# A change to a kernel

A Trainium2 kernel in raw Bass. Each change is traced through the code before it is run; then its result is given, and at the end why.

## The inputs

From the reference program:

~~~python
kernel_name = 'mk_audio_tower_d1_tok_audfeat256_r4_088b6a'
~~~

The reference program's inputs, by name, type and shape:

~~~text
x: float32 [16, 4, 375]
L0_tok_conv_w: float32 [9, 4, 4, 3]
L0_tok_conv_b: float32 [9, 4]
L0_tok_bn_gamma: float32 [9, 4]
L0_tok_bn_beta: float32 [9, 4]
L0_tok_bn_mean: float32 [9, 4]
L0_tok_bn_var: float32 [9, 4]
L0_tok_out_w: float32 [64, 4, 1]
L0_tok_out_b: float32 [64]
L0_attn_ln_gamma: float32 [64]
L0_attn_ln_beta: float32 [64]
L0_attn_W_qkv: float32 [768, 64]
L0_attn_W_gate: float32 [256, 64]
L0_attn_b_gate: float32 [256]
L0_attn_W_final: float32 [64, 256]
L0_attn_b_final: float32 [64]
L0_ffn_weight: float32 [1, 8, 64, 64]
L0_ffn_proj_w: float32 [8, 64]
L0_ffn_proj_b: float32 [8]
L0_ffn_scale: float32 [1, 1, 64]
~~~

## The kernel

This version passes the check below. Parts that the changes do not touch are left out, as marked.

~~~python
from contextlib import ExitStack
import concourse.bass as bass
from concourse import mybir
F32 = mybir.dt.float32
F16 = mybir.dt.float16
ALU = mybir.AluOpType
ACT = mybir.ActivationFunctionType
AX = mybir.AxisListType
B, CH, N = 16, 4, 375
BLOCKS, TAPS = 9, 3
C = 64
HEADS, D = 8, 32
INNER = HEADS * D
TP, TT = 125, 3
TPAD = TP + 1
HG = 2
E, PATTERNS = 8, 256
PAIRS = C // 2
LOOKS = PAIRS // 2
EPS = 1e-5
SCALE = float(D) ** -0.5
BASE = 256.0
ROUND = 1.5 * 2.0 ** 23
BC = B * CH
CUT = 188
GROUPS = HG * TT
NEG = -1
PLAN = [
    [["tokT", "R3", "look0"], ["q0", "k0", "sum"]],
    [["q1", "k1"], ["final", "look1", "look2"]],
    [["gate0", "look3"], ["gate1", "look4", "v01"]],
    [["v2", "look5", "R0", "look6"], ["sgnT", "look7", "look8"]],
    [["look9", "R1", "look10"], ["logit", "look11", "look12"]],
    [["one0", "look13", "R2"], ["one1", "look14", "look15"]],
]
STAGE = {"tokT": "P", "q0": "P", "q1": "P", "k0": "P", "k1": "P", "gate0": "P", "gate1": "P",
         "v01": "P", "v2": "P", "final": "F", "sgnT": "F", "logit": "F", "one0": "F", "one1": "F",
         "R0": "X", "R1": "X", "R2": "X", "R3": "Y", "sum": "Y"}
STAGE.update({f"look{i}": "X" for i in range(LOOKS)})
FREED_BY_ACT = {"gate0", "gate1", "sgnT", "one0", "one1", "v01", "v2"}
def uses_of(stages):
    return [n for g in PLAN for h in g for n in h if STAGE[n] in stages and n[0] != "R"]
class Ring:
    def __init__(self, stages, used, by_act, by_dve, even, before):
        self.names, self.used, self.by_act, self.by_dve, self.even = uses_of(stages), used, by_act, by_dve, even
        self.before = before
    def bank(self, name):
        return (self.names.index(name) + self.even) % 2
    def filled(self, name):
        return self.used + self.names.index(name) + 1
    def freed(self, name):
        i = self.names.index(name)
        act = name in FREED_BY_ACT
        n = sum((x in FREED_BY_ACT) == act for x in self.names[:i + 1])
        return (self.by_act if act else self.by_dve) + n
# ... lines 56 to 69 left out
        later = self.before[self.before.index(p) + 1:]
        n = sum((x in FREED_BY_ACT) == act for x in later)
        return act, (self.by_act if act else self.by_dve) - n
def build(nc, x, conv_w, conv_p, out_w, ln_g, ln_b, w_in, gate_b, w_fin, fin_b, experts, proj_w, proj_b,
          scale, c_ident, c_sel, c_sum, c_pat, c_score, c_bias, out):
    with ExitStack() as ctx:
        def sb(name, shape, dt=F32):
            return ctx.enter_context(nc.sbuf_tensor(name, shape, dt))
        def psum(name, shape, dt=F32):
            return ctx.enter_context(nc.psum_tensor(name, shape, dt))
        def sem(name):
            return ctx.enter_context(nc.semaphore(name))
        scores = psum("scores", [128, 2, 2, 512])
        attend = psum("attend", [128, 512])
        packed = psum("packed", [128, 512])
        work = psum("work", [128, 2, 512])
# ... lines 86 to 116 left out
        H = sb("H", [TP, B, TT, C])
# ... lines 118 to 121 left out
        table = sb("table", [128, 2, PAIRS * C], F16)
# ... lines 123 to 127 left out
        stack = [sb(f"stack{i}", [128, 2, 4, HG, N], F16) for i in range(2)]
        vv = [sb(f"vv{i}", [TP, TT, INNER]) for i in range(2)]
        gate = [sb(f"gate{i}", [128, HG, N]) for i in range(2)]
        mx = sb("mx", [TP, 2, 4])
        probs = sb("probs", [TP, 2, 4, N])
        rs = sb("rs", [TP, 2, 4])
        ri = sb("ri", [TP, 2, 4])
        vn = sb("vn", [TP, 2, 4, D])
        att = sb("att", [128, HG, N])
        x3 = [sb(f"x3_{i}", [TP, TT, C]) for i in range(2)]
        c3 = sb("c3", [TP, TT, C])
        q3 = sb("q3", [TP, TT, C])
        z3 = sb("z3", [TP, TT, C])
        st3 = sb("st3", [TP, 4, TT])
        zsg = sb("zsg", [TP, 2, TT, 2, C], F16)
        zxT = [sb(f"zxT{i}", [128, 2, N], F16) for i in range(2)]
        bits = sb("bits", [E, N], F16)
        onehot = [sb(f"onehot{i}", [128, 2, N], F16) for i in range(2)]
        prod = sb("prod", [128, 8, N], F16)
        pk = sb("pk", [128, N])
        dig = sb("dig", [TP, TT, PAIRS])
        yy = sb("yy", [TP, TT, PAIRS, 2])
        yo = sb("yo", [TP, TT, C])
        ld_conv, ld_x, ld_ow, ld_ex, ld_w, ld_c = (sem(n) for n in ("ld_conv", "ld_x", "ld_ow", "ld_ex", "ld_w", "ld_c"))
        consts_set = sem("consts_set")
        ones_set = sem("ones_set")
        bn_ready = sem("bn_ready")
        conv_done = sem("conv_done")
        relu_lo, relu_hi = sem("relu_lo"), sem("relu_hi")
        shifted = sem("shifted")
# ... lines 158 to 164 left out
        work_full, work_act, work_dve = sem("work_full"), sem("work_act"), sem("work_dve")
        zn_ready, pool_link, dve_link = sem("zn_ready"), sem("pool_link"), sem("dve_link")
        high_ready, stacked = sem("high_ready"), sem("stacked")
        scored, max_ready, exp_done = sem("scored"), sem("max_ready"), sem("exp_done")
        sum_inverse, v_ready, av_done, gated = sem("sum_inverse"), sem("v_ready"), sem("av_done"), sem("gated")
# ... lines 170 to 176 left out
        STEPS = B + 3
        LOOP0, LOOP1 = 4, 14
        def stages(s):
            on = {"P": 0 <= s + 1 < B, "F": 0 <= s - 1 < B, "X": 0 <= s - 2 < B, "Y": 0 <= s - 3 < B}
            return "".join(k for k in on if on[k])
# ... lines 182 to 184 left out
        def run_steps(eng, step):
            used = by_act = by_dve = 0
            before = []
            s = -1
            while s < STEPS:
                st = stages(s)
                names = uses_of(st)
                if s == LOOP0:
                    turns = (LOOP1 - LOOP0) // 2
                    with eng.Fori(0, turns) as j:
                        for k in range(2):
                            ring = Ring(st, j * (2 * len(full)) + (used + k * len(full)),
                                        j * (2 * per_act) + (by_act + k * per_act),
                                        j * (2 * per_dve) + (by_dve + k * per_dve),
                                        (used + k * len(full)) % 2, before[-2:] if k == 0 else names[-2:])
                            step(j * 2 + (s + k), (s + k) % 2, st + "A", ring)
                    used, by_act, by_dve = (used + 2 * turns * len(full), by_act + 2 * turns * per_act,
                                            by_dve + 2 * turns * per_dve)
                    s = LOOP1
                else:
                    step(s, s % 2, st + ("A" if 0 <= s < B else ""),
                         Ring(st, used, by_act, by_dve, used % 2, before[-2:]))
                    used += len(names)
                    by_act += sum(n in FREED_BY_ACT for n in names)
                    by_dve += sum(n not in FREED_BY_ACT for n in names)
                    s += 1
                before = before + names
        def transposed_tiles(bank):
            return work[:, bank, :].bitcast(F16)[:, 0:2 * TT * TPAD].rearrange("p (i n) -> p i n", n=TPAD)[:, :, 0:TP]
        def geq(eng, semaphore, count):
            if not isinstance(count, int) or count > 0:
                eng.wait_ge(semaphore, count)
        @block.sync
        def _(sp):
            sp.dma_start(xa[0][0:BC, :], x).then_inc(ld_x, 16)
            sp.dma_start(cw[:], conv_w).then_inc(ld_conv, 16)
            sp.dma_start(cp[:], conv_p).then_inc(ld_conv, 16)
            sp.dma_start(pat[:], c_pat).then_inc(ld_ex, 16)
            sp.dma_start(ex[:], experts).then_inc(ld_ex, 16)
            sp.dma_start(ow[:], out_w).then_inc(ld_ow, 16)
            for r in range(2):
                sp.dma_start(w32[C * r:C * r + C, :], w_in).then_inc(ld_w, 16)
                sp.dma_start(pw32[C * r:C * r + C, :], proj_w).then_inc(ld_w, 16)
            sp.dma_start(wf[:], w_fin).then_inc(ld_w, 16)
            sp.dma_start(gb[:], gate_b).then_inc(ld_w, 16)
            for dst, src in ((ident, c_ident), (sel, c_sel), (sums, c_sum), (score, c_score), (sbias, c_bias),
                             (pb, proj_b)):
                sp.dma_start(dst[:], src).then_inc(ld_c, 16)
            for dst, src in ((lng, ln_g), (lnb, ln_b), (finb, fin_b), (scl, scale)):
                sp.dma_start(dst[:], src.partition_broadcast(TP)).then_inc(ld_c, 16)
            def step(s, par, st, ring):
                if "Y" in st:
                    dst = out[s - 3:s - 2] if isinstance(s, int) else out[bass.ds(sp.snap(s - 3), 1)]
                    sp.wait_ge(y_ready, s - 3 + 1)
                    sp.dma_start(dst.rearrange("o (p t) c -> (o p) t c", t=TT), yo[:]).then_inc(stored, 16)
                if "P" in st:
                    b = s + 1
                    sp.wait_ge(work_dve, ring.freed("k1"))
                    geq(sp, stacked, 256 * b)
                    for r in range(4):
                        qi, ki = r // 2, 2 + r % 2
                        for h in range(4):
                            sp.dma_start(stack[1 - par][D * r:D * r + D, :, h, :, :],
                                         qk[D * h:D * h + D, qi:ki + 1:ki - qi, :, :]).then_inc(stacked, 16)
            run_steps(sp, step)
            sp.wait_ge(stored, 16 * B)
        @block.tensor
        def _(pe):
            def table_mm(i):
                bank = (attend, packed)[i % 2]
                if i == 0:
                    pe.wait_ge(ld_ex, 32)
                if i >= 2:
                    pe.wait_ge(sg_ready, i - 1)
                hp, dg, ch = i // 8, i // 4 % 2, i % 4
                pe.matmul(bank[:], pat[:, 128 * hp:128 * hp + 128], ex[:, dg, 512 * ch:512 * ch + 512],
                          start=True, stop=True).then_inc(tab_done, 1)
            pe.wait_ge(ld_conv, 32)
            pe.wait_ge(ld_x, 16)
            for n in range(BLOCKS):
# ... lines 265 to 269 left out
                for t in range(TAPS):
                    for c in range(2):
# ... lines 272 to 275 left out
                        mm = pe.matmul(scores[BC * c:BC * c + BC, n % 2, 0, lo - cuts[c][0]:hi - cuts[c][0]],
                                       cw[:, n * TAPS + k, :], cur[0:BC, lo - sh:hi - sh],
                                       start=(t == 0), stop=(t == len(spans[c]) - 1), skip_group_check=True)
                mm.then_inc(conv_done, 1)
                table_mm(n)
            pe.wait_ge(x_ready, BLOCKS)
            pe.wait_ge(ones_set, 2)
            pe.wait_ge(ld_ow, 16)
            for i in range(2 * TT):
# ... lines 285 to 287 left out
                pe.matmul(scores[0:TP, i % 4 // 2, i % 2, :], xa[BLOCKS % 2][:, t:N:TT], ow[:, 512 * bh:512 * bh + 512],
                          start=True, stop=True).then_inc(h_done, 1)
            for i in range(BLOCKS, 16):
                table_mm(i)
# ... lines 292 to 296 left out
            def step(s, par, st, ring):
                nxt = 1 - par
                def open_bank(name):
                    prev = ring.previous(name)
                    if prev:
                        pe.wait_ge(work_act if prev[0] else work_dve, prev[1])
                    return work[:, ring.bank(name), :]
                def tokT():
                    pe.wait_ge(zn_ready, s + 2)
                    o = open_bank("tokT").bitcast(F16)
                    for i in range(2):
                        for t in range(TT):
                            mm = pe.transpose(o[:, TPAD * (TT * i + t):TPAD * (TT * i + t) + TP],
                                              zsp[nxt][:, i, t, :, :].rearrange("p a c -> p (a c)"), ident[0:TP, 0:TP])
                    mm.then_inc(work_full, 1)
                def feature_major(name, col, src):
                    if name == "q0":
                        pe.wait_ge(work_dve, ring.freed("tokT"))
                    o = open_bank(name)
                    pe.matmul(o[:, 0:N], wh[:, col:col + 128], znT[:, src, :], start=True, stop=False)
                    pe.matmul(o[:, 0:N], wl[:, col:col + 128], znT[:, src, :], start=False, stop=True).then_inc(work_full, 1)
                def token_major(name, tiles):
                    o = open_bank(name)
                    for j, t in enumerate(tiles):
                        for w in (wh, wl):
                            mm = pe.matmul(o[0:TP, INNER * j:INNER * j + INNER], znT[:, 1, TP * t:TP * t + TP],
                                           w[:, 2 * INNER:3 * INNER], start=(w is wh), stop=(w is wl))
                    mm.then_inc(work_full, 1)
                def final():
                    pe.wait_ge(gated, 2 * (s - 1) + 2)
                    o = open_bank("final")
                    for t in range(TT):
                        for g in range(HG):
                            mm = pe.matmul(o[0:TP, C * t:C * t + C], att[:, g, TP * t:TP * t + TP], wfh[:, g, :],
                                           start=(g == 0), stop=(g == HG - 1))
                    mm.then_inc(work_full, 1)
                def sgnT():
                    pe.wait_ge(split_ready, s)
                    pe.wait_ge(sign_ready, s)
                    o = open_bank("sgnT").bitcast(F16)
                    for i in range(2):
                        for t in range(TT):
                            mm = pe.transpose(o[:, TPAD * (TT * i + t):TPAD * (TT * i + t) + TP],
                                              zsg[:, i, t, :, :].rearrange("p a c -> p (a c)"), ident[0:TP, 0:TP])
                    mm.then_inc(work_full, 1)
                def logit():
                    pe.wait_ge(work_act, ring.freed("sgnT"))
                    o = open_bank("logit")
                    pe.matmul(o[0:E, 0:N], pwh[:], zxT[nxt][:, 0, :], start=True, stop=False)
                    pe.matmul(o[0:E, 0:N], pwl[:], zxT[nxt][:, 0, :], start=False, stop=True).then_inc(work_full, 1)
                def one(i):
                    if i == 0:
                        pe.wait_ge(work_dve, ring.freed("logit"))
                    o = open_bank(f"one{i}")
                    pe.matmul(o[:, 0:N], score[:, 128 * i:128 * i + 128], bits[:], start=True,
                              stop=True).then_inc(work_full, 1)
                def look(r):
                    o = open_bank(f"look{r}")
                    pe.matmul(o[:, 0:N], table[:, 0, 128 * r:128 * r + 128], onehot[par][:, 0, :], start=True, stop=False)
                    pe.matmul(o[:, 0:N], table[:, 1, 128 * r:128 * r + 128], onehot[par][:, 1, :], start=False,
                              stop=True).then_inc(work_full, 1)
                def reduce(q, b):
                    if q == 0:
                        geq(pe, pk_copied, b)
                    if q < 3:
                        pe.wait_ge(work_dve, ring.freed(f"look{4 * q + 3}"))
                    for c in range(4):
                        r = 4 * q + c
                        mm = pe.matmul(packed[32 * c:32 * c + 32, 0:N], sel[:, r, :], prod[:, r % 8, :],
                                       start=(q == 0), stop=(q == 3), skip_group_check=True)
                    mm.then_inc(reduced, 1)
                def total():
                    pe.wait_ge(pk_copied, s - 2)
                    o = open_bank("sum")
                    for t in range(TT):
                        mm = pe.matmul(o[0:TP, PAIRS * t:PAIRS * t + PAIRS], pk[:, TP * t:TP * t + TP], sums[:],
                                       start=True, stop=True)
                    mm.then_inc(work_full, 1)
                def last_reduce():
                    pe.wait_ge(work_dve, ring.by_dve)
                    reduce(3, s - 3)
                def sum_queries(b, g, slot):
                    pe.wait_ge(v_ready, 6 * b + g + 1)
                    if g % TT == 0:
                        geq(pe, gated, 2 * b + g // TT)
                    for h in range(4):
                        mm = pe.matmul(attend[32 * h:32 * h + 32, 0:N], vn[:, slot, h, :], probs[:, slot, h, :],
                                       start=(g % TT == 0), stop=(g % TT == TT - 1), skip_group_check=True)
                    mm.then_inc(av_done, 1)
                todo = {"tokT": tokT, "q0": lambda: feature_major("q0", 0, 1), "q1": lambda: feature_major("q1", 128, 1),
                        "k0": lambda: feature_major("k0", INNER, 1), "k1": lambda: feature_major("k1", INNER + 128, 1),
                        "gate0": lambda: feature_major("gate0", 3 * INNER, 0),
                        "gate1": lambda: feature_major("gate1", 3 * INNER + 128, 0),
                        "v01": lambda: token_major("v01", (0, 1)), "v2": lambda: token_major("v2", (2,)),
                        "final": final, "sgnT": sgnT, "logit": logit, "one0": lambda: one(0), "one1": lambda: one(1),
                        "R0": lambda: reduce(0, s - 2), "R1": lambda: reduce(1, s - 2), "R2": lambda: reduce(2, s - 2),
                        "R3": last_reduce, "sum": total}
                for r in range(LOOKS):
                    todo[f"look{r}"] = lambda r=r: look(r)
                if "A" in st:
                    pe.wait_ge(stacked, 256 * (s + 1))
                for g in range(GROUPS):
                    hg, t = g // TT, g % TT
                    for p in range(2):
                        if "A" in st:
                            geq(pe, exp_done, 24 * s + 4 * (g - 1) + 2 * p + 2)
                            for h in range(2):
                                mm = pe.matmul(scores[0:TP, p, h, 0:N], stack[par][:, 0, 2 * p + h, hg, TP * t:TP * t + TP],
                                               stack[par][:, 1, 2 * p + h, hg, :], start=True, stop=True)
                            mm.then_inc(scored, 1)
                        for name in PLAN[g][p]:
                            if STAGE[name] in st:
                                todo[name]()
                        if p == 1:
                            if g == 0 and "F" in st:
                                sum_queries(s - 1, 5, 1)
                            if g > 0 and "A" in st:
                                sum_queries(s, g - 1, (g - 1) % 2)
            run_steps(pe, step)
        @block.scalar
        def _(act):
            def table_sign(i):
                act.wait_ge(tab_done, i + 1)
                hp, dg, ch = i // 8, i // 4 % 2, i % 4
                act.activation(sg[:, hp, dg, 512 * ch:512 * ch + 512], (attend, packed)[i % 2][:],
                               ACT.Sign).then_inc(sg_ready, 1)
            act.wait_ge(ld_conv, 32)
            for n in range(BLOCKS):
                act.wait_ge(conv_done, n + 1)
                act.activation(hr[:, CUT:N], scores[BC:2 * BC, n % 2, 0, 0:N - CUT], ACT.Relu,
                               bias=cp[BC:2 * BC, 0, n:n + 1]).then_inc(relu_hi, 1)
                table_sign(n)
            for i in range(1, 2 * TT, 2):
# ... lines 430 to 440 left out
            def step(s, par, st, ring):
                nxt = 1 - par
                def high(i):
                    name = ("q0", "q1", "k0", "k1")[i]
                    if name == "q0":
                        geq(act, stacked, 256 * (s + 1))
                    act.wait_ge(work_full, ring.filled(name))
                    act.activation(qk[:, 2 * (i // 2), i % 2, :], work[:, ring.bank(name), 0:N], ACT.Copy,
                                   scale=(-SCALE if i < 2 else 1.0)).then_inc(high_ready, 1)
                def gates(i):
                    name = f"gate{i}"
                    if i == 0:
                        geq(act, gated, 2 * s)
                    act.wait_ge(work_full, ring.filled(name))
                    act.activation(gate[nxt][:, i, :], work[:, ring.bank(name), 0:N], ACT.Tanh, bias=gbh[:, i:i + 1],
                                   scale=0.5).then_inc(work_act, 1)
                def values(name, t, n):
                    if name == "v01":
                        geq(act, v_ready, 6 * s)
                    act.wait_ge(work_full, ring.filled(name))
                    act.activation(vv[nxt][:, t:t + n, :].rearrange("p t c -> p (t c)"),
                                   work[0:TP, ring.bank(name), 0:INNER * n], ACT.Copy).then_inc(work_act, 1)
                def sign():
                    act.wait_ge(cen_ready, s)
                    for r in range(2):
                        a = act.activation(zsg[:, 1, :, r, :], c3[:], ACT.Sign)
                    a.then_inc(sign_ready, 1)
                def transposed():
                    act.wait_ge(work_full, ring.filled("sgnT"))
                    act.activation(zxT[nxt][:].rearrange("p a (t n) -> p (a t) n", t=TT),
                                   transposed_tiles(ring.bank("sgnT")), ACT.Copy).then_inc(work_act, 1)
                def one(i):
                    name = f"one{i}"
                    act.wait_ge(work_full, ring.filled(name))
                    act.activation(onehot[nxt][:, i, :], work[:, ring.bank(name), 0:N], ACT.Relu,
                                   bias=sbias[:, i:i + 1]).then_inc(work_act, 1)
                def copy_packed():
                    act.wait_ge(reduced, 4 * (s - 3) + 4)
                    act.activation(pk[:], packed[:, 0:N], ACT.Copy).then_inc(pk_copied, 1)
                todo = {"q0": lambda: high(0), "q1": lambda: high(1), "k0": lambda: high(2), "k1": lambda: high(3),
                        "gate0": lambda: gates(0), "gate1": lambda: gates(1), "v01": lambda: values("v01", 0, 2),
                        "v2": lambda: values("v2", 2, 1), "sgnT": transposed, "one0": lambda: one(0),
                        "one1": lambda: one(1), "R3": copy_packed}
                for g in range(GROUPS):
                    for p in range(2):
                        if "A" in st:
                            act.wait_ge(max_ready, 12 * s + 2 * g + p + 1)
                            if p == 0:
                                geq(act, av_done, 6 * s + g - 1)
                            for h in range(2):
                                i = 2 * p + h
                                act.activation(probs[:, g % 2, i, :], scores[0:TP, p, h, 0:N], ACT.Exp, scale=-1.0,
                                               bias=mx[:, g % 2, i:i + 1],
                                               accum_out=rs[:, g % 2, i:i + 1]).then_inc(exp_done, 1)
                        for name in PLAN[g][p]:
                            if STAGE[name] in st and name in todo:
                                todo[name]()
                        if g == 2 and p == 0 and "F" in st:
                            sign()
            run_steps(act, step)
        @block.vector
        def _(dve):
            link = [0]
            def then(ins):
                link[0] += 1
                ins.then_inc(dve_link, 1)
                dve.wait_ge(dve_link, link[0])
            for i in range(2):
                dve.memset(xa[i][BC:BC + 1, :], 1.0).then_inc(ones_set, 1)
            dve.wait_ge(ld_conv, 32)
            for n in range(BLOCKS):
                cur, new = xa[n % 2], xa[(n + 1) % 2]
                dve.wait_ge(conv_done, n + 1)
                dve.tensor_scalar(hr[:, 0:CUT], scores[0:BC, n % 2, 0, 0:CUT], cp[0:BC, 0, n:n + 1], 0.0,
                                  ALU.add, ALU.max).then_inc(relu_lo, 1)
                dve.wait_ge(relu_lo, n + 1)
                dve.wait_ge(relu_hi, n + 1)
                dve.wait_ge(shifted, n + 1)
                dve.scalar_tensor_tensor(new[0:BC, :], hr[:], bn_s[:, n:n + 1], xt[:], ALU.mult, ALU.add).then_inc(x_ready, 1)
            for i in range(0, 2 * TT, 2):
                t, bh = i // 2, i % 2
                dve.wait_ge(h_done, i + 1)
                dve.tensor_copy(H[:, 8 * bh:8 * bh + 8, t, :],
                                scores[0:TP, i % 4 // 2, 0, :].rearrange("p (b c) -> p b c", c=C)).then_inc(h_copied_v, 1)
            dve.wait_ge(h_copied_v, TT)
            dve.wait_ge(h_copied_a, TT)
            s1, v1, m1 = stat[:, 0], stat[:, 1], stat[:, 4]
            dve.tensor_reduce(s1, H[:], AX.X, ALU.add).then_inc(ln_v, 1)
            dve.wait_ge(ln_v, 1)
            dve.scalar_tensor_tensor(cen[:].rearrange("p b t c -> p (b t) c"),
# ... lines 531 to 538 left out
            dve.wait_ge(ln_a, 1)
            dve.tensor_reduce(v1, sq[:], AX.X, ALU.add).then_inc(ln_v, 1)
            dve.wait_ge(sg_ready, 16)
            dve.scalar_tensor_tensor(table[:], sg[:, :, 1, :], BASE, sg[:, :, 0, :], ALU.mult, ALU.add).then_inc(tab_ready, 1)
            dve.wait_ge(ld_c, 160)
            def step(s, par, st, ring):
                nxt = 1 - par
                def tokT():
                    dve.wait_ge(work_full, ring.filled("tokT"))
                    dve.tensor_copy(znT[:].rearrange("p a (t n) -> p (a t) n", t=TT),
                                    transposed_tiles(ring.bank("tokT"))).then_inc(work_dve, 1)
                def low(i):
                    name = ("q0", "q1", "k0", "k1")[i]
                    dve.wait_ge(high_ready, 4 * (s + 1) + (1, 3, 2, 4)[i])
                    dve.scalar_tensor_tensor(qk[:, 2 * (i // 2) + 1, i % 2, :], work[:, ring.bank(name), 0:N],
                                             (-SCALE if i < 2 else 1.0), qk[:, 2 * (i // 2), i % 2, :], ALU.mult,
                                             ALU.subtract).then_inc(work_dve, 1)
                def final():
                    dve.wait_ge(work_full, ring.filled("final"))
                    if "Y" in st or "X" in st:
                        geq(dve, y_ready, s - 2)
                    hz = H[:, bass.ds(s - 1, 1)] if not isinstance(s, int) else H[:, s - 1:s]
                    xr = x3[nxt][:].rearrange("p t c -> p (t c)")
                    dve.tensor_tensor(xr, work[0:TP, ring.bank("final"), 0:TT * C],
                                      hz.rearrange("p o t c -> p (o t c)"), ALU.add).then_inc(work_dve, 1)
                    dve.wait_ge(work_dve, ring.freed("final"))
                    dve.tensor_reduce(st3[:, 0], x3[nxt][:], AX.X, ALU.add).then_inc(cen_sum, 1)
                    dve.wait_ge(cen_sum, s)
                    dve.scalar_tensor_tensor(c3[:], st3[:, 0].unsqueeze(2).to_broadcast([TP, TT, C]), -1.0 / C, x3[nxt][:],
                                             ALU.mult, ALU.add).then_inc(cen_ready, 1)
                def variance():
                    dve.wait_ge(sq_ready, s)
                    dve.tensor_reduce(st3[:, 1], q3[:], AX.X, ALU.add).then_inc(var_ready, 1)
                    dve.wait_ge(var_ready, 2 * (s - 1) + 1)
                    dve.tensor_scalar(st3[:, 2], st3[:, 1], 1.0 / C, EPS, ALU.mult, ALU.add).then_inc(var_ready, 1)
                def logit():
                    dve.wait_ge(work_full, ring.filled("logit"))
                    dve.tensor_scalar(bits[:], work[0:E, ring.bank("logit"), 0:N], pb[:], 0.0, ALU.add,
                                      ALU.is_gt).then_inc(work_dve, 1)
                def look(r):
                    name = f"look{r}"
                    dve.wait_ge(work_full, ring.filled(name))
                    if r % 4 == 0:
                        geq(dve, reduced, 4 * (s - 2) + r // 4 - 1)
                    dve.tensor_tensor(prod[:, r % 8, :], work[:, ring.bank(name), 0:N], zxT[par][:, 1, :],
                                      ALU.mult).then_inc(work_dve, 1)
                def unpack():
                    dve.wait_ge(work_full, ring.filled("sum"))
                    geq(dve, y_ready, s - 3)
                    o = work[0:TP, ring.bank("sum"), 0:TT * PAIRS].rearrange("p (t c) -> p t c", t=TT)
                    dve.tensor_scalar(dig[:], o, 1.0 / BASE, ROUND, ALU.mult, ALU.add).then_inc(digits, 1)
                    dve.wait_ge(digits, 2 * (s - 3) + 1)
                    dve.tensor_scalar(yy[:, :, :, 1], dig[:], -ROUND, None, ALU.add).then_inc(digits, 1)
                    dve.wait_ge(digits, 2 * (s - 3) + 2)
                    dve.scalar_tensor_tensor(yy[:, :, :, 0], yy[:, :, :, 1], -BASE, o, ALU.mult, ALU.add).then_inc(work_dve, 1)
                todo = {"tokT": tokT, "q0": lambda: low(0), "q1": lambda: low(1), "k0": lambda: low(2),
                        "k1": lambda: low(3), "final": final, "logit": logit, "sum": unpack}
                for r in range(LOOKS):
                    todo[f"look{r}"] = lambda r=r: look(r)
                def inverse(b, slot, g):
                    dve.wait_ge(exp_done, 24 * b + 4 * g + 4)
                    dve.reciprocal(ri[:, slot, :], rs[:, slot, :]).then_inc(sum_inverse, 1)
                def apply_gate(b, hg, which):
                    dve.wait_ge(av_done, 6 * b + TT * hg + TT)
                    dve.scalar_tensor_tensor(att[:, hg, :], gate[which][:, hg, :], 1.0, attend[:, 0:N], ALU.add,
                                             ALU.mult).then_inc(gated, 1)
                for g in range(GROUPS):
                    for p in range(2):
                        if "A" in st:
                            dve.wait_ge(scored, 12 * s + 2 * g + p + 1)
                            dve.tensor_reduce(mx[:, g % 2, 2 * p:2 * p + 2], scores[0:TP, p, :, 0:N], AX.X,
                                              ALU.min).then_inc(max_ready, 1)
                        if p == 0:
                            if g == 0 and "F" in st:
                                inverse(s - 1, 1, 5)
                            if g > 0 and "A" in st:
                                inverse(s, (g - 1) % 2, g - 1)
                        for name in PLAN[g][p]:
                            if STAGE[name] in st and name in todo:
                                todo[name]()
                        if g == 0 and p == 1 and "F" in st:
                            apply_gate(s - 1, 1, nxt)
                        if g == 3 and p == 1 and "A" in st:
                            apply_gate(s, 0, par)
                        if g == 2 and p == 0 and "F" in st:
                            variance()
            run_steps(dve, step)
        @block.gpsimd
        def _(pool):
            link = [0]
            pool.memset(half[:], -0.5).then_inc(consts_set, 1)
            pool.wait_ge(consts_set, 1)
            pool.wait_ge(ld_conv, 32)
            pool.tensor_scalar(bn_s[:], cp[0:BC, 4, :], EPS, None, ALU.add).then_inc(bn_ready, 1)
            pool.wait_ge(bn_ready, 1)
            pool.tensor_tensor(bn_t[:], bn_s[:], half[0:BC, 0:BLOCKS], ALU.pow).then_inc(bn_ready, 1)
            pool.wait_ge(bn_ready, 2)
            pool.tensor_tensor(bn_s[:], bn_t[:], cp[0:BC, 1, :], ALU.mult).then_inc(bn_ready, 1)
# ... lines 637 to 647 left out
            def chain(ins):
                link[0] += 1
                ins.then_inc(ln_p, 1)
                pool.wait_ge(ln_p, link[0])
# ... lines 652 to 658 left out
            pool.wait_ge(ld_c, 160)
            def normalise(b, par):
                def one_b(a):
                    return a[:, bass.ds(b, 1)] if not isinstance(b, int) else a[:, b:b + 1]
                def wide(v):
                    return v.rearrange("p o t -> p (o t)").unsqueeze(2).to_broadcast([TP, TT, C])
                def rows(v):
                    return v[:].unsqueeze(1).to_broadcast([TP, TT, C])
                zt, nt = zn[:, 0], zn[:, 1]
                high = [zsp[par][:, i, :, 0, :] for i in range(2)]
                low = [zsp[par][:, i, :, 1, :] for i in range(2)]
                hb = one_b(H).rearrange("p o t c -> p (o t) c")
                k = 9 * b
                geq(pool, pool_link, k)
                geq(pool, zn_ready, b)
                def nxt(ins, i):
                    ins.then_inc(pool_link, 1)
                    pool.wait_ge(pool_link, k + i)
                cb, r1b = one_b(cen).rearrange("p o t c -> p (o t) c"), wide(one_b(stat[:, 2]))
                pool.tensor_tensor(high[0], cb, r1b, ALU.mult).then_inc(pool_link, 1)
                nxt(pool.tensor_tensor(zt, cb, r1b, ALU.mult), 2)
                nxt(pool.tensor_tensor(tmp[:], zt, wide(one_b(stat[:, 3])), ALU.mult), 3)
                nxt(pool.tensor_tensor(nt, tmp[:], rows(lng), ALU.mult), 4)
                pool.tensor_tensor(high[1], nt, rows(lnb), ALU.add).then_inc(pool_link, 1)
                pool.tensor_tensor(tmp[:], zt, rows(finb), ALU.add).then_inc(pool_link, 1)
                nxt(pool.tensor_tensor(nt, nt, rows(lnb), ALU.add), 7)
                pool.tensor_tensor(hb, hb, tmp[:], ALU.add).then_inc(pool_link, 1)
                pool.tensor_tensor(low[0], zt, high[0], ALU.subtract).then_inc(pool_link, 1)
                pool.tensor_tensor(low[1], nt, high[1], ALU.subtract).then_inc(zn_ready, 1)
            normalise(0, 0)
            def step(s, par, st, ring):
                nxt = 1 - par
                def scale_values(b, g, slot, which):
                    pool.wait_ge(sum_inverse, 6 * b + g + 1)
                    geq(pool, av_done, 6 * b + g - 1)
                    hg, t = g // TT, g % TT
                    pool.tensor_tensor(vn[:, slot], vv[which][:, t, 128 * hg:128 * hg + 128].rearrange("p (h d) -> p h d", d=D),
                                       ri[:, slot, :].unsqueeze(2).to_broadcast([TP, 4, D]), ALU.mult).then_inc(v_ready, 1)
                def square():
                    pool.wait_ge(cen_ready, s)
                    pool.tensor_tensor(q3[:], c3[:], c3[:], ALU.mult).then_inc(sq_ready, 1)
                def norm3():
                    k = 3 * (s - 1)
                    pool.wait_ge(var_ready, 2 * s)
                    geq(pool, split_ready, s - 1)
                    pool.tensor_tensor(st3[:, 3], st3[:, 2], half[0:TP, 0:TT], ALU.pow).then_inc(norm_link, 1)
                    pool.wait_ge(norm_link, k + 1)
                    wide = st3[:, 3].unsqueeze(2).to_broadcast([TP, TT, C])
                    pool.tensor_tensor(zsg[:, 0, :, 0, :], c3[:], wide, ALU.mult).then_inc(norm_link, 1)
                    pool.tensor_tensor(z3[:], c3[:], wide, ALU.mult).then_inc(norm_link, 1)
                    pool.wait_ge(norm_link, k + 3)
                    pool.tensor_tensor(zsg[:, 0, :, 1, :], z3[:], zsg[:, 0, :, 0, :], ALU.subtract).then_inc(split_ready, 1)
                def output():
                    pool.wait_ge(work_dve, ring.freed("sum"))
                    geq(pool, stored, 16 * (s - 3))
                    y3 = yy[:].rearrange("p t c g -> p t (c g)")
                    pool.tensor_tensor(yo[:], y3, scl[:].unsqueeze(1).to_broadcast([TP, TT, C]), ALU.mult).then_inc(out_link, 1)
                    pool.wait_ge(out_link, s - 2)
                    pool.tensor_tensor(yo[:], yo[:], x3[nxt][:], ALU.add).then_inc(y_ready, 1)
                if "F" in st:
                    scale_values(s - 1, 5, 1, nxt)
                if "Y" in st:
                    output()
                if "A" in st:
                    scale_values(s, 0, 0, par)
                if "F" in st:
                    square()
                if "A" in st:
                    scale_values(s, 1, 1, par)
                if "F" in st:
                    norm3()
                if "A" in st:
                    scale_values(s, 2, 0, par)
                if not isinstance(s, int) or s + 2 < B:
                    normalise(s + 2, par)
                if "A" in st:
                    for g in range(3, 5):
                        scale_values(s, g, g % 2, par)
            run_steps(pool, step)
_ORDER = ["x", "conv_w", "conv_p", "out_w", "ln_g", "ln_b", "w_in", "gate_b", "w_fin", "fin_b", "experts",
          "proj_w", "proj_b", "scale", "c_ident", "c_sel", "c_sum", "c_pat", "c_score", "c_bias"]
def kernel(**a):
    import numpy as np
    import concourse.bacc as bacc
    from concourse.bass_utils import run_bass_kernel_spmd
    f = {k: np.ascontiguousarray(v) for k, v in a.items()}
    z = lambda *s: np.zeros(s, np.float32)
    conv = z(BC, BLOCKS * TAPS, BC)
    ow = z(BC + 1, B * C)
    cwt = f["L0_tok_conv_w"].transpose(2, 0, 3, 1).reshape(CH, BLOCKS * TAPS, CH)
# ... lines 749 to 752 left out
    par = np.stack([f["L0_tok_conv_b"], f["L0_tok_bn_gamma"], f["L0_tok_bn_beta"], f["L0_tok_bn_mean"],
                    f["L0_tok_bn_var"]])
    cp = np.ascontiguousarray(np.tile(par.transpose(2, 0, 1), (2 * B, 1, 1)))
# ... lines 756 to 762 left out
    sums = np.tile(np.eye(PAIRS, dtype=np.float32), (4, 1))
    bit = ((np.arange(PATTERNS)[None, :] >> np.arange(E)[:, None]) & 1).astype(np.float32)
    score = (2 * (2 * bit - 1)).astype(np.float16)
    bias = (-(2 * bit - 1).sum(0) - (E - 1)).reshape(2, 128).T
# ... lines 767 to 776 left out
    for name in _ORDER:
        v = np.ascontiguousarray(given[name])
        arrays[f"in_{name}"] = v
        args.append(nc.dram_tensor(f"in_{name}", v.shape, mybir.dt.from_np(v.dtype), kind="ExternalInput").ap())
    args.append(nc.dram_tensor("out_0", (B, N, C), F32, kind="ExternalOutput").ap())
# ... lines 782 to 785 left out
~~~

## The check

Each version is built for the chip and then run in the instruction-level simulator with its race detector on. The run must end, and the outputs must be finite and agree with the reference within bounds. A version can fail by a data race, a semaphore race, a deadlock, NaN or inf, wrong values, a read of memory that it has not written, or a refusal by the build. The simulator fills memory that was never written with NaN and refuses most reads of bytes that still belong to an earlier tile.

## Change 1, to the kernel above

~~~diff
--- before.py
+++ after.py
@@ -24,22 +24,33 @@
 BC = B * CH
 CUT = 188
 GROUPS = HG * TT
-NEG = -1
+ACT_LATER, DVE_LATER = 0, 1
+SIGN_AT, VAR_AT, GATE_AT = 5, 5, 2
 PLAN = [
-    [["tokT", "R3", "look0"], ["q0", "k0", "sum"]],
-    [["q1", "k1"], ["final", "look1", "look2"]],
-    [["gate0", "look3"], ["gate1", "look4", "v01"]],
-    [["v2", "look5", "R0", "look6"], ["sgnT", "look7", "look8"]],
-    [["look9", "R1", "look10"], ["logit", "look11", "look12"]],
-    [["one0", "look13", "R2"], ["one1", "look14", "look15"]],
+    ["R3", "tokT", "one0", "one1"], ["q0", "k0", "look0"],
+    ["q1", "k1", "look1"], ["final", "sum", "look2"],
+    ["gate0", "look3", "R0"], ["look4", "gate1", "look5"],
+    ["v01", "look6", "look7"], ["R1", "v2", "look8"],
+    ["sgnT", "look9", "look10"], ["look11", "look12", "R2"],
+    ["logit", "look13"], ["look14", "look15"],
 ]
+HALVES = len(PLAN)
 STAGE = {"tokT": "P", "q0": "P", "q1": "P", "k0": "P", "k1": "P", "gate0": "P", "gate1": "P",
-         "v01": "P", "v2": "P", "final": "F", "sgnT": "F", "logit": "F", "one0": "F", "one1": "F",
+         "v01": "P", "v2": "P", "final": "F", "sgnT": "F", "logit": "F", "one0": "X", "one1": "X",
          "R0": "X", "R1": "X", "R2": "X", "R3": "Y", "sum": "Y"}
 STAGE.update({f"look{i}": "X" for i in range(LOOKS)})
 FREED_BY_ACT = {"gate0", "gate1", "sgnT", "one0", "one1", "v01", "v2"}
 def uses_of(stages):
-    return [n for g in PLAN for h in g for n in h if STAGE[n] in stages and n[0] != "R"]
+    return [n for row in PLAN for n in row if STAGE[n] in stages and n[0] != "R"]
+def rows_later(todo, stages, later):
+    rows = [[] for _ in PLAN]
+    at = 0
+    for h, row in enumerate(PLAN):
+        for n in row:
+            if STAGE[n] in stages and n in todo:
+                at = max(at, min(h + later(n), HALVES - 1))
+                rows[at].append(n)
+    return rows
 class Ring:
     def __init__(self, stages, used, by_act, by_dve, even, before):
         self.names, self.used, self.by_act, self.by_dve, self.even = uses_of(stages), used, by_act, by_dve, even
@@ -142,7 +153,7 @@
         zsg = sb("zsg", [TP, 2, TT, 2, C], F16)
         zxT = [sb(f"zxT{i}", [128, 2, N], F16) for i in range(2)]
         bits = sb("bits", [E, N], F16)
-        onehot = [sb(f"onehot{i}", [128, 2, N], F16) for i in range(2)]
+        onehot = sb("onehot", [128, 2, N], F16)
         prod = sb("prod", [128, 8, N], F16)
         pk = sb("pk", [128, N])
         dig = sb("dig", [TP, TT, PAIRS])
@@ -346,14 +357,16 @@
                     pe.matmul(o[0:E, 0:N], pwl[:], zxT[nxt][:, 0, :], start=False, stop=True).then_inc(work_full, 1)
                 def one(i):
                     if i == 0:
-                        pe.wait_ge(work_dve, ring.freed("logit"))
+                        pe.wait_ge(work_dve, ring.by_dve)
                     o = open_bank(f"one{i}")
                     pe.matmul(o[:, 0:N], score[:, 128 * i:128 * i + 128], bits[:], start=True,
                               stop=True).then_inc(work_full, 1)
                 def look(r):
+                    if r == 0:
+                        pe.wait_ge(work_act, ring.freed("one1"))
                     o = open_bank(f"look{r}")
-                    pe.matmul(o[:, 0:N], table[:, 0, 128 * r:128 * r + 128], onehot[par][:, 0, :], start=True, stop=False)
-                    pe.matmul(o[:, 0:N], table[:, 1, 128 * r:128 * r + 128], onehot[par][:, 1, :], start=False,
+                    pe.matmul(o[:, 0:N], table[:, 0, 128 * r:128 * r + 128], onehot[:, 0, :], start=True, stop=False)
+                    pe.matmul(o[:, 0:N], table[:, 1, 128 * r:128 * r + 128], onehot[:, 1, :], start=False,
                               stop=True).then_inc(work_full, 1)
                 def reduce(q, b):
                     if q == 0:
@@ -393,25 +406,26 @@
                         "R3": last_reduce, "sum": total}
                 for r in range(LOOKS):
                     todo[f"look{r}"] = lambda r=r: look(r)
-                if "A" in st:
-                    pe.wait_ge(stacked, 256 * (s + 1))
-                for g in range(GROUPS):
-                    hg, t = g // TT, g % TT
-                    for p in range(2):
-                        if "A" in st:
-                            geq(pe, exp_done, 24 * s + 4 * (g - 1) + 2 * p + 2)
-                            for h in range(2):
-                                mm = pe.matmul(scores[0:TP, p, h, 0:N], stack[par][:, 0, 2 * p + h, hg, TP * t:TP * t + TP],
-                                               stack[par][:, 1, 2 * p + h, hg, :], start=True, stop=True)
-                            mm.then_inc(scored, 1)
-                        for name in PLAN[g][p]:
-                            if STAGE[name] in st:
-                                todo[name]()
-                        if p == 1:
-                            if g == 0 and "F" in st:
-                                sum_queries(s - 1, 5, 1)
-                            if g > 0 and "A" in st:
-                                sum_queries(s, g - 1, (g - 1) % 2)
+                def scores_of(of, h, slots):
+                    geq(pe, exp_done, 2 * (12 * of + h) - 2)
+                    hg, t, p = h // 2 // TT, h // 2 % TT, h % 2
+                    for i in range(2):
+                        mm = pe.matmul(scores[0:TP, p, i, 0:N], slots[:, 0, 2 * p + i, hg, TP * t:TP * t + TP],
+                                       slots[:, 1, 2 * p + i, hg, :], start=True, stop=True)
+                    mm.then_inc(scored, 1)
+                for h in range(HALVES):
+                    if h == 1 and "F" in st:
+                        sum_queries(s - 1, 5, 1)
+                    if h > 1 and h % 2 == 1 and "A" in st:
+                        sum_queries(s, h // 2 - 1, (h // 2 - 1) % 2)
+                    if h < HALVES - 1 and "A" in st:
+                        scores_of(s, h + 1, stack[par])
+                    if h == HALVES - 1 and "P" in st:
+                        pe.wait_ge(stacked, 256 * (s + 2))
+                        scores_of(s + 1, 0, stack[nxt])
+                    for name in PLAN[h]:
+                        if STAGE[name] in st:
+                            todo[name]()
             run_steps(pe, step)
         @block.scalar
         def _(act):
@@ -472,7 +486,7 @@
                 def one(i):
                     name = f"one{i}"
                     act.wait_ge(work_full, ring.filled(name))
-                    act.activation(onehot[nxt][:, i, :], work[:, ring.bank(name), 0:N], ACT.Relu,
+                    act.activation(onehot[:, i, :], work[:, ring.bank(name), 0:N], ACT.Relu,
                                    bias=sbias[:, i:i + 1]).then_inc(work_act, 1)
                 def copy_packed():
                     act.wait_ge(reduced, 4 * (s - 3) + 4)
@@ -481,22 +495,21 @@
                         "gate0": lambda: gates(0), "gate1": lambda: gates(1), "v01": lambda: values("v01", 0, 2),
                         "v2": lambda: values("v2", 2, 1), "sgnT": transposed, "one0": lambda: one(0),
                         "one1": lambda: one(1), "R3": copy_packed}
-                for g in range(GROUPS):
-                    for p in range(2):
-                        if "A" in st:
-                            act.wait_ge(max_ready, 12 * s + 2 * g + p + 1)
-                            if p == 0:
-                                geq(act, av_done, 6 * s + g - 1)
-                            for h in range(2):
-                                i = 2 * p + h
-                                act.activation(probs[:, g % 2, i, :], scores[0:TP, p, h, 0:N], ACT.Exp, scale=-1.0,
-                                               bias=mx[:, g % 2, i:i + 1],
-                                               accum_out=rs[:, g % 2, i:i + 1]).then_inc(exp_done, 1)
-                        for name in PLAN[g][p]:
-                            if STAGE[name] in st and name in todo:
-                                todo[name]()
-                        if g == 2 and p == 0 and "F" in st:
-                            sign()
+                rows = rows_later(todo, st, lambda n: ACT_LATER)
+                for h in range(HALVES):
+                    g, p = h // 2, h % 2
+                    if "A" in st:
+                        act.wait_ge(max_ready, 12 * s + h + 1)
+                        if p == 0:
+                            geq(act, av_done, 6 * s + g - 1)
+                        for i in (2 * p, 2 * p + 1):
+                            act.activation(probs[:, g % 2, i, :], scores[0:TP, p, i % 2, 0:N], ACT.Exp, scale=-1.0,
+                                           bias=mx[:, g % 2, i:i + 1],
+                                           accum_out=rs[:, g % 2, i:i + 1]).then_inc(exp_done, 1)
+                    for name in rows[h]:
+                        todo[name]()
+                    if h == SIGN_AT and "F" in st:
+                        sign()
             run_steps(act, step)
         @block.vector
         def _(dve):
@@ -602,26 +615,25 @@
                     dve.wait_ge(av_done, 6 * b + TT * hg + TT)
                     dve.scalar_tensor_tensor(att[:, hg, :], gate[which][:, hg, :], 1.0, attend[:, 0:N], ALU.add,
                                              ALU.mult).then_inc(gated, 1)
-                for g in range(GROUPS):
-                    for p in range(2):
-                        if "A" in st:
-                            dve.wait_ge(scored, 12 * s + 2 * g + p + 1)
-                            dve.tensor_reduce(mx[:, g % 2, 2 * p:2 * p + 2], scores[0:TP, p, :, 0:N], AX.X,
-                                              ALU.min).then_inc(max_ready, 1)
-                        if p == 0:
-                            if g == 0 and "F" in st:
-                                inverse(s - 1, 1, 5)
-                            if g > 0 and "A" in st:
-                                inverse(s, (g - 1) % 2, g - 1)
-                        for name in PLAN[g][p]:
-                            if STAGE[name] in st and name in todo:
-                                todo[name]()
-                        if g == 0 and p == 1 and "F" in st:
-                            apply_gate(s - 1, 1, nxt)
-                        if g == 3 and p == 1 and "A" in st:
-                            apply_gate(s, 0, par)
-                        if g == 2 and p == 0 and "F" in st:
-                            variance()
+                rows = rows_later(todo, st, lambda n: DVE_LATER)
+                for h in range(HALVES):
+                    g, p = h // 2, h % 2
+                    if "A" in st:
+                        dve.wait_ge(scored, 12 * s + h + 1)
+                        dve.tensor_reduce(mx[:, g % 2, 2 * p:2 * p + 2], scores[0:TP, p, :, 0:N], AX.X,
+                                          ALU.min).then_inc(max_ready, 1)
+                    if h == 0 and "F" in st:
+                        inverse(s - 1, 1, 5)
+                    if h > 0 and p == 0 and "A" in st:
+                        inverse(s, (g - 1) % 2, g - 1)
+                    if h == GATE_AT and "F" in st:
+                        apply_gate(s - 1, 1, nxt)
+                    if h == GATE_AT + 6 and "A" in st:
+                        apply_gate(s, 0, par)
+                    for name in rows[h]:
+                        todo[name]()
+                    if h == VAR_AT and "F" in st:
+                        variance()
             run_steps(dve, step)
         @block.gpsimd
         def _(pool):
@@ -717,23 +729,22 @@
                     pool.tensor_tensor(yo[:], yo[:], x3[nxt][:], ALU.add).then_inc(y_ready, 1)
                 if "F" in st:
                     scale_values(s - 1, 5, 1, nxt)
+                if "A" in st:
+                    for g in range(2):
+                        scale_values(s, g, g, par)
+                if "F" in st:
+                    square()
                 if "Y" in st:
                     output()
-                if "A" in st:
-                    scale_values(s, 0, 0, par)
-                if "F" in st:
-                    square()
-                if "A" in st:
-                    scale_values(s, 1, 1, par)
                 if "F" in st:
                     norm3()
                 if "A" in st:
-                    scale_values(s, 2, 0, par)
+                    for g in range(2, 4):
+                        scale_values(s, g, g % 2, par)
                 if not isinstance(s, int) or s + 2 < B:
                     normalise(s + 2, par)
                 if "A" in st:
-                    for g in range(3, 5):
-                        scale_values(s, g, g % 2, par)
+                    scale_values(s, 4, 0, par)
             run_steps(pool, step)
 _ORDER = ["x", "conv_w", "conv_p", "out_w", "ln_g", "ln_b", "w_in", "gate_b", "w_fin", "fin_b", "experts",
           "proj_w", "proj_b", "scale", "c_ident", "c_sel", "c_sum", "c_pat", "c_score", "c_bias"]
~~~

### Trace

1. The hunks in order.
- Constants: `NEG` goes; `ACT_LATER, DVE_LATER = 0, 1` and `SIGN_AT, VAR_AT, GATE_AT = 5, 5, 2` come in. `PLAN` becomes twelve flat rows. `one0`/`one1` move from stage F to X. `rows_later` is new.
- `onehot`: two buffers become one.
- PE `one` waits on `ring.by_dve`; `look(0)` waits on `one1`; looks read the single `onehot`.
- PE loop: scores are issued one half ahead, half 0 of the next image at row 11; `sum_queries` moves to the start of odd rows.
- ACT: `one` writes the single `onehot`; the loop runs over `rows` with delay 0.
- DVE: names run one row later; the gate is applied at rows 2 and 8, the variance at row 5.
- Pool: `output()` moves behind `scale_values(s, 0)`, `scale_values(s, 1)` and `square()`; later calls are regrouped.

2. Ring counts. The full list has 9 P names, 3 F names (`final`, `sgnT`, `logit`), 18 X names and `sum`: 31, as before, since only stage letters and positions moved. `freed` counts the names of one freeing engine in PLAN order. `rows_later` keeps that order because `at = max(at, ...)` never falls, and the clamp to `HALVES - 1` keeps every free inside its step. So `freed` matches the order in which DVE and ACT increment. Part of `previous` is left out; its printed end counts back from `by_act` or `by_dve`, which fits `before[-2:]`.

3. Scores one half ahead: is a bank overwritten too early? At row h, `scores_of(s, h + 1, ...)` waits for `2 * (12 * s + h + 1) - 2` = 24s + 2h exponentials, meaning halves 0 to h-1 are finished. Half h+1 shares its banks with half h-1, whose maximum precedes its exponentials through `max_ready`. At s=-1 the count is -2, so `geq` skips. Row 11 then waits for `stacked` 256, which comes from DMAs after `work_dve` reached `freed("k1")`; DVE had passed both `h_copied` waits by then, so the prologue's PSUM reads are behind. The last image, 15, gets its half 0 at s=14, where P is still on. The counts line up.

4. `onehot` with one buffer. ACT writes it at `one0` of step s after `work_full` reaches `one0`, a matmul issued behind the previous step's `look15`; the Trainium skill's TensorE page states that matmuls complete in program order. The reads in looks wait for `work_act` at `ring.freed("one1")`. `bits` comes from the previous step's `logit`, covered by `ring.by_dve`; the next `logit` write waits for a matmul behind both `one` matmuls. No hazard there.

5. Delayed DVE rows: can PE row r wait for DVE row r+1 while DVE waits for scores? DVE row r+1 needs `scored` 12s + r + 2, issued at the start of PE row r, ahead of the names. For example, PE row 0 `one1` needs `tokT` freed, which DVE does in row 1; half 1 scores are already issued. `R0` in row 4 needs `look3`, freed in DVE row 5; half 5 scores were issued at the start of row 4. This closes for ordinary names.

6. Gate. DVE row 2 waits for `av_done` 6(s-1)+6, issued at the start of PE row 1. `final` in PE row 3 needs `gated` 2s, given in DVE row 2. `sum_queries(s, 0)` in row 3 needs the same. Row 8's `apply_gate(s, 0, par)` needs `av_done` 6s+3 from PE row 7, and `sum_queries(s, 3)` in row 9 needs `gated` 2s+1. All are reachable.

7. Now `final` on DVE, whose body the diff does not touch: `if "Y" in st or "X" in st: geq(dve, y_ready, s - 2)`. Who raises `y_ready` to s-2? `output()` does it once per Y step, for image s-3: the first is in step 3 and leaves 1, the step-s call leaves s-2. So `final` in step s waits for `output()` of that same step. The reason is visible: `output()` reads `x3[nxt]` of image s-3, and `final` writes `x3[nxt]` for image s-1, of the same parity.

8. What does `output()` wait for? `pool.wait_ge(work_dve, ring.freed("sum"))`. `sum` is freed by DVE in `unpack`. In the new PLAN the row is `["final", "sum", "look2"]`, so both land in DVE row 4, with `final` first. DVE executes in queue order, so `unpack` cannot start before `final` passes its wait. In the earlier PLAN `sum` stood in the second list, ahead of `final`, so the chain was open.

9. Run by hand. s=1: st has P, F and A, neither X nor Y, so no wait. s=2: st has P, F, X, A; `geq(dve, y_ready, 0)` emits nothing. s=3: st has P, F, X, Y, A; DVE row 4 finishes the maximum of half 4 and the inverse, then `final` waits for `work_full`, which PE gives in row 3, then for `y_ready` >= 1. No `output()` has run. Step 3's `output()` waits for `freed("sum")`, whose increment ends `unpack`, queued behind `final`. DVE waits for Pool, Pool for DVE.

10. Is there a second path? Pool now runs `square()` before `output()`. `square` has `pool.wait_ge(cen_ready, s)`, and `cen_ready` reaches 3 only at the end of `final` in step 3. Again `final` needs `output`, which sits behind `square`, which needs `final`. This cycle exists even without the `sum` order. No other increment of `y_ready` appears in the printed lines; `sp` only waits on it. Lines left out near the semaphore declarations cannot supply one per image in that order without contradicting the count `s - 3 + 1` that `sp` uses.

11. Does something fail before step 3? In steps -1 to 2 the places checked above hold. `sign()` at row 5 waits for `cen_ready` s from DVE row 4. `variance()` at row 5 waits for `sq_ready` s, from Pool's `square` after `scale_values(s, 1)`, whose inverse is in DVE row 4 before the names. `sgnT` in row 8 follows. Nothing stalls, and no unordered access shows. The new operands stay in the same memories with the same shapes, so the build rules are not strained.

12. Weighing. Two independent cycles, both through `geq(dve, y_ready, s - 2)`, close at s=3 on every schedule, since all involved queues run in order and the waits have no other source. The forecast is a hang in step 3: DVE held in `final`, Pool held in `square` before `output`, with PE, ACT and SP stopping behind them.

Verdict before the run: it deadlocks (chance of passing: 2 in 100).

### Result

The version deadlocked.

~~~text
DeadlockException: Deadlock detected!
simulate(): machine quiescent with 44 timeline(s) still parked — deadlock:
  core 0 I-146: parked on SemWait { wait: SyncWait { sync_type: semaphore, id: 153, ant_name: Some("y_ready"), wait_mode: sem_ge_imm, wait_value: Some(1), wait_reg: None }, receive_overhead_ns: 0 }
  core 0 I-2664: parked on SemWait { wait: SyncWait { sync_type: semaphore, id: 126, ant_name: Some("work_full"), wait_mode: sem_ge_imm, wait_value: Some(73), wait_reg: None }, receive_overhead_ns: 8 }
  core 0 I-3477: parked on SemWait { wait: SyncWait { sync_type: semaphore, id: 153, ant_name: Some("y_ready"), wait_mode: sem_ge_imm, wait_value: Some(1), wait_reg: None }, receive_overhead_ns: 7 }
[cut]
~~~

## Trying a fix

Steps 7 to 10 found it. Both `y_ready` waits want 1, the step-3 value: likely DVE `final` (I-3477) and SP (I-146). I-2664's `work_full` 73 is 60 + 13: ACT awaits `gate0`, whose bank `sum` holds. Both cycles need cutting: `sum` before `final`, `output` before `square`.

~~~diff
--- before.py
+++ after.py
@@ -29,5 +29,5 @@
 PLAN = [
     ["R3", "tokT", "one0", "one1"], ["q0", "k0", "look0"],
-    ["q1", "k1", "look1"], ["final", "sum", "look2"],
+    ["q1", "k1", "look1"], ["sum", "final", "look2"],
     ["gate0", "look3", "R0"], ["look4", "gate1", "look5"],
     ["v01", "look6", "look7"], ["R1", "v2", "look8"],
@@ -733,8 +733,8 @@
                     for g in range(2):
                         scale_values(s, g, g, par)
+                if "Y" in st:
+                    output()
                 if "F" in st:
                     square()
-                if "Y" in st:
-                    output()
                 if "F" in st:
                     norm3()
~~~

In row 4 DVE gives the inverse for `scale_values(s, 1)`, then `unpack` frees `sum`; Pool runs `output`, `final` passes, and `square` follows. The ring counts follow PLAN, so they move with the swap: `look2` now waits for `sum` and `gate0` for `final`, both freed in DVE row 4 with half 4 already issued. The stage counts stay. The remaining risk is a later fault that step 3 hid, such as in the one-half-ahead scores, or in the unprinted part of `previous`. Chance of passing: 88 in 100.

The patched version passed the check.

The run confirms that with both orders restored the version completes step 3 and passes; it was not run on a chip. Neither hunk was tested alone. The patch cures the fault; what it gives up is `final` ahead of `sum` in `PLAN` and `square()` ahead of `output()` on Pool. In the failed run PE does not get as far as the bank wait of `gate0`: it stops one use earlier, at `look2`, whose bank the unfreed `final` holds.

## Why change 1 failed

The deciding rule is that a wait cannot pass if what raises it needs work queued behind that wait. It comes from the code's waits and the Trainium skill's PSUM page, which calls the VectorE and GpSimdE queues strict FIFO. Before the change, `sum` stood ahead of `final` in PLAN, and `output()` ahead of `square()` on Pool, so the same wait was safe. A chip would hang too (not run).

The trace in hindsight. The forecast was right, and by the real cause. Steps 7, 8 and 10 decided it, and they hold. The counts hold when redone from the code: 31 ring uses, 24s+2h exponentials, `av_done` 6(s-1)+6 and `scored` 12s+r+2.

The result fits DVE stalling in `final` in step 3, as step 9 worked out. Pool's wait is not in the printed part of the message; by the order of the code it is `cen_ready` in `square()`, as step 12 has it, so in this version Pool does not reach the wait in `output()` that step 9 follows. Step 2 rested partly on the left-out part of `previous`, and step 10 on unseen lines adding no increment of `y_ready`; the message bears the latter out. The patched version has neither cycle, and its pass shows no later fault behind step 3.

To carry over. When a change reorders work on in-order engines, take each wait that the reordering can affect, including waits in untouched bodies, and check that neither the producer nor anything ahead of it on its own queue needs, directly or through another engine, work that stands behind that wait on the consumer's queue. Work that stands ahead of the wait may be needed: in the patched version `scale_values(s, 1)` precedes `output()` and needs DVE's inverse, which comes before `final`.
